# A change to a kernel

A Trainium2 kernel in Tile for eight cores. Each change is traced through the code before it is run; then its result is given, and at the end why.

## The inputs

From the reference program:

~~~python
kernel_name = 'mk_prb_d1_jaxref_r4_92fa31'
~~~

The reference program's inputs, by name, type and shape, before any split over the cores:

~~~text
L0_attn_x: bfloat16 [2, 1024, 512]
L0_attn_Wq: bfloat16 [512, 512]
L0_attn_Wk: bfloat16 [512, 512]
L0_attn_Wv: bfloat16 [512, 512]
L0_attn_Wo: bfloat16 [512, 512]
L0_ffn_router_weight: bfloat16 [8, 512]
L0_ffn_e_score_correction_bias: bfloat16 [8]
L0_ffn_gate_w: bfloat16 [8, 352, 512]
L0_ffn_up_w: bfloat16 [8, 352, 512]
L0_ffn_down_w: bfloat16 [8, 512, 352]
L0_ffn_shared_gate_w: bfloat16 [704, 512]
L0_ffn_shared_up_w: bfloat16 [704, 512]
L0_ffn_shared_down_w: bfloat16 [512, 704]
~~~

## The kernel

This version passes the check below.

~~~python
import concourse.bass as bass
from concourse import masks, mybir
BF = mybir.dt.bfloat16
F32 = mybir.dt.float32
ALU = mybir.AluOpType
ACTF = mybir.ActivationFunctionType
AX = mybir.AxisListType
GROUPS = [list(range(8))]
T = 1024
NT = 8
D = 512
KB = 4
E = 8
IE = 88
IS = 176
FH = E * IE + IS
NF = 7
HD = 32
def input_shard_spec():
    q = ("core_b", "hbm")
    return {
        "L0_attn_x": ("core_a", None, None),
        "L0_attn_Wq": (q, None),
        "L0_attn_Wk": (q, None),
        "L0_attn_Wv": (q, None),
        "L0_attn_Wo": (None, q),
        "L0_ffn_gate_w": (None, q, None),
        "L0_ffn_up_w": (None, q, None),
        "L0_ffn_down_w": (None, None, q),
        "L0_ffn_shared_gate_w": (q, None),
        "L0_ffn_shared_up_w": (q, None),
        "L0_ffn_shared_down_w": (None, q),
    }
def frows(t):
    return min(128, FH - 128 * t)
def kernel(tc, ins, outs):
    nc = tc.nc
    out = outs[0]
    x = ins["L0_attn_x"][0]
    cwD = nc.dram_tensor("cw_bounce", [E, T], BF)
    from contextlib import ExitStack
    with ExitStack() as st:
        cst = st.enter_context(tc.sbuf_pool(name="cst", bufs=1))
        big = st.enter_context(tc.sbuf_pool(name="big", bufs=1))
        wk = st.enter_context(tc.sbuf_pool(name="wk", bufs=3))
        pp = st.enter_context(tc.sbuf_pool(name="pp", bufs=4))
        ps = st.enter_context(tc.psum_pool(name="ps", bufs=1))
        def mm(shape, dt=F32, name="mm"):
            return ps.tile(shape, dt, name=name, tag="mm", bufs=4)
        def sp(shape, name="sp"):
            return ps.tile(shape, F32, name=name, tag="sp", bufs=2)
        xs = big.tile([128, NT, D], BF, name="xs")
        xv = x.rearrange("(t p) f -> p t f", p=128)
        for i in range(4):
            nc.sync.dma_start(out=xs[:, 2 * i:2 * i + 2, :], in_=xv[:, 2 * i:2 * i + 2, :])
        wT = big.tile([128, 3, KB, 128], BF, name="wT")
        for i, n in enumerate(("Wq", "Wk", "Wv")):
            nc.sync.dma_start_transpose(out=wT[:, i], in_=ins["L0_attn_" + n][:, :])
        seed = cst.tile([128, 1], F32, name="seed")
        nc.vector.memset(seed[:], 0.0)
        nc.scalar.activation(seed[:], seed[:], ACTF.Silu)
        rw = cst.tile([E, D], BF, name="rw")
        nc.scalar.dma_start(out=rw[:], in_=ins["L0_ffn_router_weight"][:, :])
        bias_b = cst.tile([128, E], BF, name="bias_b")
        nc.scalar.dma_start(out=bias_b[:], in_=ins["L0_ffn_e_score_correction_bias"][:].partition_broadcast(128))
        guT = big.tile([128, 2, KB, FH], BF, name="guT")
        for c0 in (0, E * IE // 2):
            for i, name in enumerate(("gate_w", "up_w")):
                flat = ins["L0_ffn_" + name][:, :, :].rearrange("e i d -> (e i) d")
                c1 = c0 + E * IE // 2
                nc.sync.dma_start_transpose(out=guT[:, i, :, c0:c1], in_=flat[c0:c1, :])
        for i, name in enumerate(("gate_w", "up_w")):
            nc.sync.dma_start_transpose(out=guT[:, i, :, E * IE:FH], in_=ins["L0_ffn_shared_" + name][:, :])
        woT = big.tile([128, D], BF, name="woT")
        nc.sync.dma_start_transpose(out=woT[:].unsqueeze(1), in_=ins["L0_attn_Wo"][:, :])
        dn = big.tile([128, KB, 128 * NF], BF, name="dn")
        dT = big.tile([128, NF, D], BF, name="dT")
        dw = ins["L0_ffn_down_w"]
        nc.gpsimd.memset(dn[:, :, FH:128 * NF], 0.0)
        for b in range(KB):
            nc.sync.dma_start(
                out=dn[:, b, 0:E * IE].rearrange("p (e j) -> p e j", e=E),
                in_=dw[:, 128 * b:128 * b + 128, :].rearrange("e p j -> p e j"))
        nc.sync.dma_start(out=dn[:, :, E * IE:FH],
                          in_=ins["L0_ffn_shared_down_w"][:, :].rearrange("(b p) f -> p b f", p=128))
        for b in range(KB):
            nc.sync.dma_start_transpose(out=dT[:, :, 128 * b:128 * b + 128], in_=dn[:, b, :])
        ident = cst.tile([128, 128], BF, name="ident")
        masks.make_identity(nc, ident[:])
        mhalf = cst.tile([128, NT], F32, name="mhalf")
        nc.gpsimd.memset(mhalf[:], -0.5)
        ident4 = cst.tile([128, 128], BF, name="ident4")
        nc.gpsimd.tensor_scalar(out=ident4[:], in0=ident[:], scalar1=0.25, scalar2=None, op0=ALU.mult)
        ones = cst.tile([128, 32], BF, name="ones")
        nc.vector.memset(ones[:], 1.0)
        neg1 = cst.tile([128, 128], BF, name="neg1")
        nc.vector.memset(neg1[:], -1.0)
        mA = cst.tile([128, 4, 128], BF, name="mA")
        mB = cst.tile([128, 32], BF, name="mB")
        tA = cst.tile([128, 4, 128], BF, name="tA")
        tB = cst.tile([128, 32], BF, name="tB")
        i32 = cst.tile([128, 32], BF, name="i32")
        def build_masks():
            for tl in (mA, tA):
                nc.gpsimd.memset(tl[:].rearrange("p a b -> p (a b)").bitcast(F32), 0.0)
            nc.gpsimd.memset(mB[:], -30000.0)
            nc.gpsimd.memset(tB[:], -30000.0)
            for g in range(4):
                r = slice(32 * g, 32 * g + 32)
                nc.gpsimd.affine_select(out=mB[r, :], in_=mB[r, :], pattern=[[1, 32]], compare_op=ALU.is_ge,
                                        fill=0.0, base=0, channel_multiplier=-1)
                nc.gpsimd.affine_select(out=tB[r, :], in_=tB[r, :], pattern=[[-1, 32]], compare_op=ALU.is_ge,
                                        fill=0.0, base=0, channel_multiplier=1)
            with nc.allow_low_precision("sums of a one and zeros"):
                nc.vector.tensor_reduce(out=i32[:], in_=ident[:].rearrange("p (g c) -> p c g", g=4), axis=AX.X,
                                        op=ALU.add)
            for b in range(4):
                nc.vector.tensor_copy(mA[:, b, 32 * b:32 * b + 31], i32[:, 1:32])
                nc.vector.tensor_copy(tA[:, b, 32 * b + 1:32 * b + 32], i32[:, 0:31])
                if b > 0:
                    nc.vector.tensor_copy(mA[:, b, 0:32 * b], i32[:, 0:1].broadcast_to([128, 32 * b]))
                if b < 3:
                    nc.vector.tensor_copy(tA[:, b, 32 * b + 32:128], i32[:, 31:32].broadcast_to([128, 96 - 32 * b]))
        qT = big.tile([128, T], BF, name="qT")
        kT = big.tile([128, T], BF, name="kT")
        vS = big.tile([128, NT, 128], BF, name="vS")
        mx = big.tile([128, NT, 128], BF, name="mx")
        mT = big.tile([128, T], BF, name="mT")
        order = tc.manual_schedule(engines={mybir.EngineType.PE})
        st.enter_context(order)
        rwT = cst.tile([128, KB, E], BF, name="rwT")
        def warm(n):
            pt = mm([128, 128], F32, "warm")
            for i in range(n):
                nc.tensor.matmul(pt[:], lhsT=ident[:], rhs=ident[:], start=True, stop=True)
        def router_weights():
            pt = mm([128, KB, E], BF, "pt")
            for k in range(KB):
                nc.tensor.transpose(pt[:, k, :], rw[:, 128 * k:128 * k + 128], ident[0:E, 0:E])
            nc.scalar.copy(rwT[:], pt[:])
        xnT = big.tile([128, KB, T], BF, name="xnT")
        mv = cst.tile([128, NT, 2], F32, name="mv")
        rstd = cst.tile([128, NT], F32, name="rstd")
        lg = mm([128, NT, E], F32, "lg")
        stt = cst.tile([128, NT, 6], F32, name="stt")
        xn = big.tile([128, NT, D], BF, name="xn")
        nmn = cst.tile([128, NT], F32, name="nmn")
        junk = [cst.tile([128, D], BF, name=f"junk{i}") for i in range(2)]
        RD = D ** -0.5
        def stats(t):
            nc.vector.bn_stats(stt[:, t, :], xs[:, t, :])
            nc.vector.bn_aggr(mv[:, t, :], stt[:, t, :])
        def stats_act(t):
            nc.scalar.activation(junk[0][:], xs[:, t, :], ACTF.Identity, scale=-RD / D, accum_out=nmn[:, t:t + 1])
            nc.scalar.activation(junk[1][:], xs[:, t, :], ACTF.Square, scale=RD, bias=nmn[:, t:t + 1],
                                 accum_out=mv[:, t, 1:2])
        def mean_act(t):
            nc.gpsimd.tensor_scalar(out=mv[:, t, 0:1], in0=nmn[:, t:t + 1], scalar1=-1.0 / RD, scalar2=None,
                                    op0=ALU.mult)
        def ln_rstd(a, b):
            ts = slice(a, b)
            nc.gpsimd.tensor_scalar(out=rstd[:, ts], in0=mv[:, ts, 1], scalar1=1e-5, scalar2=None, op0=ALU.add)
            nc.gpsimd.tensor_tensor(rstd[:, ts], rstd[:, ts], mhalf[:, ts], ALU.pow)
        def norm(t):
            nc.vector.tensor_scalar(out=xn[:, t, :], in0=xs[:, t, :], scalar1=mv[:, t, 0:1], scalar2=rstd[:, t:t + 1],
                                    op0=ALU.subtract, op1=ALU.mult)
        def xn_trans(t, evac=nc.scalar.copy):
            pt = mm([128, KB, 128], BF, "pt")
            for k in range(KB):
                nc.tensor.transpose(pt[:, k, :], xn[:, t, 128 * k:128 * k + 128], ident[:])
            evac(xnT[:, :, 128 * t:128 * t + 128], pt[:])
        part_qk = [sp([128, 2, 512], "qk") for _ in range(2)]
        part_v = {}
        def proj_qk(j):
            n, c = j // 2, 256 * (j % 2)
            for i in range(2):
                for k in range(KB):
                    nc.tensor.matmul(part_qk[i][:, n, c:c + 256], lhsT=wT[:, i, k, :],
                                     rhs=xnT[:, k, 256 * j:256 * j + 256], start=(k == 0), stop=(k == KB - 1))
        def evac_q(n):
            nc.scalar.mul(qT[:, 512 * n:512 * n + 512], part_qk[0][:, n, :], HD ** -0.5)
        def evac_k(n):
            nc.vector.tensor_copy(kT[:, 512 * n:512 * n + 512], part_qk[1][:, n, :])
        def proj_v(j, evac=nc.scalar.copy):
            n = j // 2
            if j % 2 == 0:
                part_v[n] = mm([128, 4, 128], F32, "vp")
            vp = part_v[n]
            for t in (2 * j, 2 * j + 1):
                for k in range(KB):
                    nc.tensor.matmul(vp[:, t % 4, :], lhsT=xnT[:, k, 128 * t:128 * t + 128],
                                     rhs=wT[:, 2, k, :], start=(k == 0), stop=(k == KB - 1))
            if j % 2:
                evac(vS[:, 4 * n:4 * n + 4, :], vp[:])
        def router(t):
            for k in range(KB):
                nc.tensor.matmul(lg[:, t, :], lhsT=xnT[:, k, 128 * t:128 * t + 128], rhs=rwT[:, k, :],
                                 start=(k == 0), stop=(k == KB - 1))
        gtie = cst.tile([128, NT, 4], F32, name="gtie")
        etie = cst.tile([128, NT, E], F32, name="etie")
        ezer = cst.tile([128, NT, E], F32, name="ezer")
        CWB = big.tile([128, NF - 1, T], BF, name="CWB")
        def tie_breaks():
            nc.gpsimd.iota(etie[:], pattern=[[0, NT], [1, E]], base=0, channel_multiplier=0,
                           allow_small_or_imprecise_dtypes=True)
            nc.gpsimd.tensor_scalar(out=gtie[:], in0=etie[:, :, 0:4], scalar1=-2.0 ** -22, scalar2=None, op0=ALU.mult)
            nc.gpsimd.tensor_scalar(out=ezer[:], in0=etie[:], scalar1=-1e-30, scalar2=None, op0=ALU.mult)
            nc.gpsimd.tensor_scalar(out=etie[:], in0=etie[:], scalar1=-2.0 ** -22, scalar2=1.0, op0=ALU.mult, op1=ALU.add)
            nc.gpsimd.memset(CWB[64:128, 5, :].bitcast(F32), 1.001937866210938)
        pend = {}
        def row_max(qt, chunks=(0, 1)):
            w = 128 * (qt + 1)
            qs = slice(128 * qt, 128 * qt + 128)
            for ci in chunks:
                c = 512 * ci
                if c >= w:
                    continue
                wc = min(512, w - c)
                diag = c + wc == w
                s = [sp([128, 2, 512], "smax") for _ in range(2)]
                for h in range(4):
                    r = slice(32 * h, 32 * h + 32)
                    nc.tensor.matmul(s[h // 2][:, h % 2, 0:wc], lhsT=qT[r, qs], rhs=kT[r, c:c + wc],
                                     start=True, stop=not diag, tile_position=(32 * h, 0))
                if diag:
                    for b in range(4):
                        for h in range(4):
                            r = slice(32 * h, 32 * h + 32)
                            o = wc - 128 + 32 * b
                            nc.tensor.matmul(s[h // 2][:, h % 2, o:o + 32], lhsT=mA[r, b, :], rhs=mB[r, :],
                                             start=False, stop=b == 3, tile_position=(32 * h, 0))
                if w <= 512:
                    dst = [mx[:, qt, 0:64:32], mx[:, qt, 64:128:32]]
                else:
                    m = wk.tile([128, 4], F32, name="mpart", bufs=4)
                    pend.setdefault(qt, []).append(m)
                    dst = [m[:, 0:2], m[:, 2:4]]
                for a in range(2):
                    nc.vector.tensor_reduce(out=dst[a], in_=s[a][:, :, 0:wc], axis=AX.X, op=ALU.max)
                if len(pend.get(qt, ())) == 2:
                    nc.vector.tensor_tensor(mx[:, qt, 0:128:32], pend[qt][0][:], pend[qt][1][:], ALU.max)
        def max_rows(q0, q1):
            pt = mm([128, 2, 128], BF, "ptm")
            for i, qt in enumerate((q0, q1)):
                nc.tensor.transpose(pt[:, i, :], mx[:, qt, :], ident[:])
            nc.vector.tensor_copy(mT[:, 128 * q0:128 * q1 + 128], pt[:].rearrange("p a b -> p (a b)"))
        ET = mybir.EngineType
        with tc.manual_schedule(engines={ET.PE, ET.DVE, ET.Activation, ET.Pool}):
            build_masks()
            nc.gpsimd.memset(mx[:].rearrange("p a b -> p (a b)").bitcast(F32), 0.0)
            warm(44)
            for t in (1, 3):
                stats_act(t)
            stats(0)
            ln_rstd(0, 1)
            stats(2)
            mean_act(1)
            ln_rstd(1, 3)
            stats(4)
            norm(0)
            norm(1)
            norm(2)
            mean_act(3)
            ln_rstd(3, 5)
            stats(5)
            ln_rstd(5, 6)
            norm(3)
            stats(7)
            norm(4)
            stats(6)
            ln_rstd(6, 8)
            norm(5)
            xn_trans(0)
            warm(4)
            xn_trans(1)
            warm(4)
            xn_trans(2)
            proj_qk(0)
            xn_trans(3)
            router_weights()
            proj_v(0)
            proj_qk(1)
            xn_trans(4)
            norm(6)
            norm(7)
            proj_v(1)
            xn_trans(5)
            evac_q(0)
            for t in range(4):
                router(t)
            xn_trans(6, nc.vector.tensor_copy)
            evac_k(0)
            proj_qk(2)
            xn_trans(7)
            proj_v(2)
            for t in range(4, NT):
                router(t)
            proj_qk(3)
            evac_q(1)
            evac_k(1)
            proj_v(3)
            tie_breaks()
        R3 = [128, NT, E]
        score = cst.tile(R3, F32, name="score")
        nc.scalar.activation(score[:], lg[:], ACTF.Tanh, scale=0.5)
        nc.vector.tensor_scalar(out=score[:], in0=score[:], scalar1=0.5, scalar2=0.5, op0=ALU.mult, op1=ALU.add)
        sfc = cst.tile(R3, F32, name="sfc")
        nc.vector.tensor_tensor(sfc[:], score[:], bias_b[:].unsqueeze(1).broadcast_to(R3), ALU.add)
        sft = cst.tile(R3, F32, name="sft")
        nc.vector.tensor_tensor(sft[:], sfc[:], etie[:], ALU.mult)
        def top2(v, n, nm):
            sh = [128, NT, n]
            m1 = wk.tile([128, NT], F32, name=nm + "m1")
            nc.vector.tensor_reduce(out=m1[:], in_=v[:], axis=AX.X, op=ALU.max)
            o1 = wk.tile(sh, F32, name=nm + "o1")
            nc.vector.tensor_tensor(o1[:], v[:], m1[:].unsqueeze(2).broadcast_to(sh), ALU.is_equal)
            nc.vector.scalar_tensor_tensor(out=o1[:], in0=o1[:], scalar=-3e38, in1=v[:], op0=ALU.mult, op1=ALU.add)
            m2 = wk.tile([128, NT], F32, name=nm + "m2")
            nc.vector.tensor_reduce(out=m2[:], in_=o1[:], axis=AX.X, op=ALU.max)
            sl = wk.tile(sh, F32, name=nm + "s")
            nc.vector.tensor_tensor(sl[:], v[:], m2[:].unsqueeze(2).broadcast_to(sh), ALU.is_ge)
            return sl
        gsum = cst.tile([128, NT, 4], F32, name="gsum")
        sv = sfc[:].rearrange("p t (g s) -> p t g s", s=2)
        nc.vector.tensor_tensor(gsum[:], sv[:, :, :, 0], sv[:, :, :, 1], ALU.add)
        gab = cst.tile([128, NT, 4], F32, name="gab")
        nc.vector.scalar_tensor_tensor(out=gab[:], in0=gsum[:], scalar=-1.0, in1=gsum[:], op0=ALU.mult, op1=ALU.max)
        nc.vector.tensor_tensor(gab[:], gab[:], gtie[:], ALU.mult)
        nc.vector.tensor_tensor(gsum[:], gsum[:], gab[:], ALU.add)
        gsel = top2(gsum, 4, "g")
        msk = cst.tile(R3, F32, name="msk")
        nc.vector.tensor_tensor(msk[:].rearrange("p t (g s) -> p t g s", s=2),
                                sft[:].rearrange("p t (g s) -> p t g s", s=2),
                                gsel[:].unsqueeze(3).broadcast_to([128, NT, 4, 2]), ALU.mult)
        nc.vector.tensor_tensor(msk[:], msk[:], ezer[:], ALU.add)
        esel = top2(msk, E, "e")
        wsel = cst.tile(R3, F32, name="wsel")
        nc.vector.tensor_tensor(wsel[:], score[:], esel[:], ALU.mult)
        wsum = cst.tile([128, NT], F32, name="wsum")
        nc.vector.tensor_reduce(out=wsum[:], in_=wsel[:], axis=AX.X, op=ALU.add)
        nc.vector.tensor_scalar(out=wsum[:], in0=wsum[:], scalar1=1e-20, scalar2=None, op0=ALU.add)
        wrec = cst.tile([128, NT], F32, name="wrec")
        nc.vector.reciprocal(wrec[:], wsum[:])
        cw = cst.tile([128, E, NT], BF, name="cw")
        nc.vector.scalar_tensor_tensor(out=cw[:].rearrange("p e t -> p t e"), in0=wsel[:], scalar=2.5,
                                       in1=wrec[:].unsqueeze(2).broadcast_to(R3), op0=ALU.mult, op1=ALU.mult)
        def spread_weights():
            pt = mm([64, 128], BF, "ptc")
            nc.tensor.transpose(pt[:], cw[:].rearrange("p e t -> p (e t)"), ident[:])
            cwT = cst.tile([64, 128], BF, name="cwT")
            nc.vector.tensor_copy(cwT[:], pt[:])
            nc.sync.dma_start(out=cwD.rearrange("e (t p) -> (e t) p", p=128), in_=cwT[:])
            for t in range(NF - 1):
                f = 128 * t
                while f < min(128 * t + 128, E * IE):
                    e = f // IE
                    f2 = min((e + 1) * IE, 128 * t + 128)
                    nc.sync.dma_start(out=CWB[f - 128 * t:f2 - 128 * t, t, :],
                                      in_=cwD[e:e + 1, :].broadcast_to([f2 - f, T]))
                    f = f2
        hT = big.tile([128, NF, T], BF, name="hT")
        def ffn_up(t, n, pool):
            r = frows(t)
            cs = slice(512 * n, 512 * n + 512)
            gu = []
            for i in range(2):
                g = mm([128, 512], F32, "gu")
                for k in range(KB):
                    nc.tensor.matmul(g[0:r, :], lhsT=guT[:, i, k, 128 * t:128 * t + r], rhs=xnT[:, k, cs],
                                     start=(k == 0), stop=(k == KB - 1))
                gu.append(g)
            a = wk.tile([128, 512], BF, name="sil", bufs=4)
            nc.scalar.activation(a[0:r, :], gu[0][0:r, :], ACTF.Silu)
            if pool:
                b = wk.tile([128, 512], BF, name="ub", bufs=3)
                nc.scalar.copy(b[:], gu[1][:])
                nc.gpsimd.tensor_tensor(hT[:, t, cs], a[:], b[:], ALU.mult)
            else:
                nc.vector.tensor_tensor(hT[0:r, t, cs], a[0:r, :], gu[1][0:r, :], ALU.mult)
        chunks = [(0, 0), (1, 0), (2, 0), (3, 0), (4, 0), (4, 1), (5, 0), (5, 1), (6, 0), (6, 1), (7, 0), (7, 1)]
        extra = {3: spread_weights, 6: lambda: max_rows(0, 1), 7: lambda: max_rows(2, 3), 10: lambda: max_rows(4, 5),
                 13: lambda: max_rows(6, 7)}
        up = [(t, n) for n in range(2) for t in range(NF)]
        unweighted = []
        for i, (t, n) in enumerate(up):
            ffn_up(t, n, i in (0, 1, 2, 4, 8, 10, 11))
            if t < NF - 1:
                unweighted.append((t, slice(512 * n, 512 * n + 512)))
            if i < len(chunks):
                row_max(chunks[i][0], (chunks[i][1],))
            if i in extra:
                extra[i]()
            if i >= 3:
                for tw, cs in unweighted:
                    nc.gpsimd.tensor_tensor(hT[:, tw, cs], hT[:, tw, cs], CWB[:, tw, cs], ALU.mult)
                unweighted = []
        pTs, pOs, oTs = {}, {}, {}
        def scores_t(blk, jp):
            q0 = 256 * blk
            pT = pTs[blk, jp] = pp.tile([128, 4, 512], BF, name="pT", bufs=4)
            diag = jp == blk
            s = [sp([128, 2, 512], "sT") for _ in range(2)]
            rows = [slice(32 * h, 32 * h + 32) for h in range(4)]
            kj = [slice(256 * jp, 256 * jp + 128), slice(256 * jp + 128, 256 * jp + 256)]
            def o(h, a, b):
                return s[h // 2][:, h % 2, a:b]
            for h in range(4):
                m = mT[32 * h:32 * h + 1, q0:q0 + 256]
                if diag:
                    rhs = m.rearrange("p (a b) -> p a b", a=2).unsqueeze(2).broadcast_to([1, 2, 2, 128])
                    dst = s[h // 2][:, h % 2, :].rearrange("p (a c b) -> p a c b", a=2, c=2)
                else:
                    rhs = m.unsqueeze(1).broadcast_to([1, 2, 256])
                    dst = s[h // 2][:, h % 2, :].rearrange("p (a b) -> p a b", a=2)
                nc.tensor.matmul(dst, lhsT=neg1[32 * h:32 * h + 1, :], rhs=rhs, start=True, stop=False,
                                 tile_position=(32 * h, 0))
            c0 = 128 if diag else 0
            for h in range(4):
                nc.tensor.matmul(o(h, c0, c0 + 256), lhsT=kT[rows[h], kj[0]], rhs=qT[rows[h], q0:q0 + 256],
                                 start=False, stop=False, tile_position=(32 * h, 0))
            for h in range(4):
                nc.tensor.matmul(o(h, c0 + 256, 512), lhsT=kT[rows[h], kj[1]], rhs=qT[rows[h], q0 + c0:q0 + 256],
                                 start=False, stop=not diag, tile_position=(32 * h, 0))
            if diag:
                for off in (128, 384):
                    for b in range(4):
                        for h in range(4):
                            c = off + 32 * b
                            nc.tensor.matmul(o(h, c, c + 32), lhsT=tA[rows[h], b, :], rhs=tB[rows[h], :],
                                             start=False, stop=off == 384 and b == 3, tile_position=(32 * h, 0))
            for a in range(2):
                nc.scalar.activation(pT[:, 2 * a:2 * a + 2, c0:512], s[a][:, :, c0:512], ACTF.Exp)
        open_y, done, ready, ychs = {}, [], set(), {}
        YS = 288
        def down_gen():
            for tt in range(NT):
                if tt < NT - 1:
                    y = mm([128, D], F32, "y")
                    parts = [(y[:], slice(0, D))]
                else:
                    y = [sp([128, 2, 512], "y") for _ in range(2)]
                    parts = [(y[0][:, 0, 0:YS], slice(0, YS)), (y[1][:, 0, 0:D - YS], slice(YS, D))]
                open_y[tt] = parts
                for t in range(NF):
                    r = frows(t)
                    for o, cs in parts:
                        nc.tensor.matmul(o, lhsT=hT[0:r, t, 128 * tt:128 * tt + 128], rhs=dT[0:r, t, cs],
                                         start=(t == 0), stop=False)
                    if t == NF - 1 and tt < NT - 2:
                        done.append(tt)
                    yield
                if tt >= NT - 2:
                    for o, cs in parts:
                        nc.tensor.matmul(o, lhsT=ident4[:], rhs=xs[:, tt, cs], start=False, stop=False)
                    yield
        downs = down_gen()
        def project(tt):
            blk, half = tt // 2, tt % 2
            if half == 0:
                ychs[blk] = wk.tile([128, 2, D], BF, name="ych", bufs=2)
            (y, _), = open_y.pop(tt)
            nc.tensor.matmul(y, lhsT=oTs[blk][:, 128 * half:128 * half + 128], rhs=woT[:], start=False, stop=True)
            nc.vector.scalar_tensor_tensor(out=ychs[blk][:, half, :], in0=xs[:, tt, :], scalar=0.25, in1=y,
                                           op0=ALU.mult, op1=ALU.add)
            if half == 1:
                scatter(blk)
                todo.append((reduce, blk))
        def fill(n):
            for _ in range(n):
                if done and done[0] // 2 in ready:
                    project(done.pop(0))
                elif len(done) < 2:
                    next(downs, None)
        def pv(blk, jp):
            pT = pTs[blk, jp]
            if jp == 0:
                pOs[blk] = [mm([128, 256], F32, "po") for _ in range(2)]
            nj = 2 * blk + 2
            for den in (1, 0):
                for j in (2 * jp, 2 * jp + 1):
                    a = 128 if j == nj - 1 else 0
                    c = 256 * (j % 2) + (128 if jp == blk else 0)
                    for h in range(4):
                        nc.tensor.matmul(pOs[blk][den][32 * h:32 * h + 32, a:256],
                                         lhsT=ones[:] if den else vS[:, j, 32 * h:32 * h + 32],
                                         rhs=pT[:, h, c:c + 256 - a],
                                         start=(j == 0), stop=(j == nj - 1), tile_position=(0, 32 * h))
            if jp == blk:
                rc = wk.tile([128, 256], F32, name="rc", bufs=2)
                oT = oTs[blk] = wk.tile([128, 256], BF, name="oT", bufs=2)
                halves = [slice(128 * half, 128 * half + 128) for half in range(2)]
                for group in [halves] if blk < 3 else [[hs] for hs in halves]:
                    for hs in group:
                        nc.vector.reciprocal(rc[:, hs], pOs[blk][1][:, hs])
                    for hs in group:
                        nc.vector.tensor_tensor(oT[:, hs], pOs[blk][0][:, hs], rc[:, hs], ALU.mult)
        recvs, fins = {}, {}
        for blk in range(3):
            recvs[blk] = big.tile([128, 8, 2, 64], BF, name=f"recv{blk}")
            fins[blk] = big.tile([128, 2, 2, 8, 64], BF, name=f"fin{blk}")
        for half in range(2):
            recvs['l', half] = big.tile([128, 8, 64], BF, name=f"recvl{half}")
            fins['l', half] = big.tile([128, 2, 8, 64], BF, name=f"finl{half}")
        def send(i, dst, src, **pattern):
            inc = cc.remote_dma_broadcast_einops(dst[:], src[:], remote_sem=cc.sems[i], **pattern)
            cc.wait_inc(cc.sems[i], inc, acquire=[dst[:]])
        def scatter(blk):
            send(2 * blk, recvs[blk], ychs[blk], rearrange="R p t (S f) -> S p R t f")
        def reduce(blk):
            red = wk.tile([128, 2, 2, 64], BF, name="red", bufs=2)
            rv = recvs[blk][:].rearrange("p (b r) t f -> p b r t f", b=2)
            t2 = wk.tile([128, 2, 2, 2, 64], F32, name="t2", bufs=2)
            eng = nc.vector if blk == 2 else nc.gpsimd
            eng.tensor_tensor(t2[:], rv[:, :, 0:2], rv[:, :, 2:4], ALU.add)
            eng.tensor_tensor(red[:], t2[:, :, 0], t2[:, :, 1], ALU.add)
            send(2 * blk + 1, fins[blk], red, repeat="R p b t f -> S p b t R f")
        def store(blk):
            for b in range(2):
                nc.sync.dma_start(
                    out=out[b, 256 * blk:256 * blk + 256].rearrange("(t p) f -> p t f", p=128),
                    in_=fins[blk][:, b].rearrange("p t r f -> p t (r f)"))
        def last_project(half):
            tt = NT - 2 + half
            ych = ychs[tt, 'l'] = wk.tile([128, D], BF, name="ychl", bufs=2)
            for i, (y, cs) in enumerate(open_y[tt]):
                nc.tensor.matmul(y, lhsT=oTs[3][:, 128 * half:128 * half + 128], rhs=woT[:, cs], start=False, stop=True)
                if half == 0 or i == 1:
                    nc.scalar.copy(ych[:, cs], y)
                else:
                    nc.vector.tensor_copy(ych[:, cs], y)
        def last_scatter(half):
            send(6 + half, recvs['l', half], ychs[NT - 2 + half, 'l'], rearrange="R p (S f) -> S p R f")
        def last_gather(half):
            red = wk.tile([128, 2, 64], BF, name="redl", bufs=2)
            rv = recvs['l', half][:].rearrange("p (b r) f -> p b r f", b=2)
            t2 = wk.tile([128, 2, 2, 64], F32, name="t2l", bufs=2)
            nc.vector.tensor_tensor(t2[:], rv[:, :, 0:2], rv[:, :, 2:4], ALU.add)
            nc.vector.tensor_tensor(red[:], t2[:, :, 0], t2[:, :, 1], ALU.add)
            send(8 + half, fins['l', half], red, repeat="R p b f -> S p b R f")
        def last_store(half):
            r0 = T - 256 + 128 * half
            (nc.sync, nc.scalar)[half].dma_start(
                out=out[:, r0:r0 + 128].rearrange("b p f -> p b f"),
                in_=fins['l', half][:].rearrange("p b r f -> p b (r f)"))
        st.enter_context(tc.manual_schedule(engines={mybir.EngineType.PE, mybir.EngineType.DVE}))
        cc = st.enter_context(tc.collective(
            replica_groups=GROUPS, sems=10, shared_outs=[b[:] for b in [*recvs.values(), *fins.values()]]))
        rounds = [(b, j) for b in range(4) for j in range(b + 1)]
        ydown = [8, 4, 8, 6, 6, 5, 7, 6, 3, 3, 8]
        todo = []
        for i in range(len(rounds) + 1):
            now, todo = todo, []
            if i < len(rounds):
                scores_t(*rounds[i])
            n = ydown[i]
            if i > 0:
                blk, jp = rounds[i - 1]
                if jp == 0 and blk > 0:
                    ready.add(blk - 1)
                    fill(2)
                    n -= 2
                pv(blk, jp)
            if i == len(rounds):
                fill(n - 4)
                last_project(0)
                last_scatter(0)
                n = 4
            fill(n)
            for f, blk in now:
                f(blk)
                if f is reduce:
                    todo.append((store, blk))
        last_project(1)
        last_scatter(1)
        for f in (last_gather, last_store):
            for half in range(2):
                f(half)
        for f, blk in todo:
            f(blk)
~~~

## The check

Each version is built for the chip and then run in the instruction-level simulator with its race detector on. The run must end, and the outputs must be finite and agree with the reference within bounds. A version can fail by a data race, a semaphore race, a deadlock, NaN or inf, wrong values, a read of memory that it has not written, or a refusal by the build. The simulator fills memory that was never written with NaN and refuses most reads of bytes that still belong to an earlier tile. Tile gives a tile its slot at its first write; tiles of one tag take their slots in the order in which the code first writes them, while other ready work may be reordered; a deadlock over slots is found when the kernel is built.

## Change 1, to the kernel above

~~~diff
--- before.py
+++ after.py
@@ -126,7 +126,7 @@
         vS = big.tile([128, NT, 128], BF, name="vS")
         mx = big.tile([128, NT, 128], BF, name="mx")
         mT = big.tile([128, T], BF, name="mT")
-        order = tc.manual_schedule(engines={mybir.EngineType.PE})
+        order = tc.manual_schedule(engines={mybir.EngineType.PE, mybir.EngineType.Pool})
         st.enter_context(order)
         rwT = cst.tile([128, KB, E], BF, name="rwT")
         def warm(n):
@@ -348,7 +348,7 @@
             pt = mm([64, 128], BF, "ptc")
             nc.tensor.transpose(pt[:], cw[:].rearrange("p e t -> p (e t)"), ident[:])
             cwT = cst.tile([64, 128], BF, name="cwT")
-            nc.vector.tensor_copy(cwT[:], pt[:])
+            nc.scalar.copy(cwT[:], pt[:])
             nc.sync.dma_start(out=cwD.rearrange("e (t p) -> (e t) p", p=128), in_=cwT[:])
             for t in range(NF - 1):
                 f = 128 * t
@@ -369,31 +369,32 @@
                     nc.tensor.matmul(g[0:r, :], lhsT=guT[:, i, k, 128 * t:128 * t + r], rhs=xnT[:, k, cs],
                                      start=(k == 0), stop=(k == KB - 1))
                 gu.append(g)
-            a = wk.tile([128, 512], BF, name="sil", bufs=4)
+            a = wk.tile([128, 512], BF, name="sil", bufs=6)
             nc.scalar.activation(a[0:r, :], gu[0][0:r, :], ACTF.Silu)
             if pool:
-                b = wk.tile([128, 512], BF, name="ub", bufs=3)
+                b = wk.tile([128, 512], BF, name="ub", bufs=6)
                 nc.scalar.copy(b[:], gu[1][:])
                 nc.gpsimd.tensor_tensor(hT[:, t, cs], a[:], b[:], ALU.mult)
             else:
                 nc.vector.tensor_tensor(hT[0:r, t, cs], a[0:r, :], gu[1][0:r, :], ALU.mult)
         chunks = [(0, 0), (1, 0), (2, 0), (3, 0), (4, 0), (4, 1), (5, 0), (5, 1), (6, 0), (6, 1), (7, 0), (7, 1)]
-        extra = {3: spread_weights, 6: lambda: max_rows(0, 1), 7: lambda: max_rows(2, 3), 10: lambda: max_rows(4, 5),
+        extra = {2: spread_weights, 6: lambda: max_rows(0, 1), 7: lambda: max_rows(2, 3), 10: lambda: max_rows(4, 5),
                  13: lambda: max_rows(6, 7)}
         up = [(t, n) for n in range(2) for t in range(NF)]
         unweighted = []
         for i, (t, n) in enumerate(up):
-            ffn_up(t, n, i in (0, 1, 2, 4, 8, 10, 11))
+            if i in extra:
+                extra[i]()
+            ffn_up(t, n, i in (0, 1, 2, 3, 4, 5, 6, 8, 10))
             if t < NF - 1:
                 unweighted.append((t, slice(512 * n, 512 * n + 512)))
             if i < len(chunks):
                 row_max(chunks[i][0], (chunks[i][1],))
-            if i in extra:
-                extra[i]()
-            if i >= 3:
-                for tw, cs in unweighted:
-                    nc.gpsimd.tensor_tensor(hT[:, tw, cs], hT[:, tw, cs], CWB[:, tw, cs], ALU.mult)
-                unweighted = []
+            for tw, cs in unweighted[:2 if i > 6 else 1] if i > 4 else []:
+                nc.gpsimd.tensor_tensor(hT[:, tw, cs], hT[:, tw, cs], CWB[:, tw, cs], ALU.mult)
+                unweighted.remove((tw, cs))
+        for tw, cs in unweighted:
+            nc.gpsimd.tensor_tensor(hT[:, tw, cs], hT[:, tw, cs], CWB[:, tw, cs], ALU.mult)
         pTs, pOs, oTs = {}, {}, {}
         def scores_t(blk, jp):
             q0 = 256 * blk
~~~

### Trace

1. The hunks in diff order:
 - The outer `manual_schedule` set gains `Pool`.
 - The `cwT` evacuation moves from VectorE to ScalarE: a PSUM `ptc` tile (tag "mm") into SBUF `cwT`.
 - Tag "sil" goes from 4 to 6 slots and "ub" from 3 to 6, each slot [128, 512] BF.
 - `extra` moves `spread_weights` from key 3 to 2, and the extras now run before `ffn_up(t, n, …)` of the trip.
 - The pool set changes from (0,1,2,4,8,10,11) to (0,1,2,3,4,5,6,8,10).
 - The weighting of `hT` by `CWB` is spread over trips with a slice of `unweighted`, and a closing loop is added.

2. Does Pool in program order close a cycle? Pool emission in the FFN section is:
 - the products of trips 0 to 4;
 - at trip 5 its product, then the weighting of (0,0);
 - at trip 6 its product, then the weighting of (1,0).

 The first weighting needs `CWB`, which needs the `cwD` DMAs, then `cwT`, then the transpose, then `cw`. The `cw` chain runs on VectorE and ScalarE from `lg`, `etie`, `gtie` and `ezer`. `tie_breaks()` emits those three on Pool earlier, inside the inner schedule. No link of that chain waits on a later Pool instruction, so it closes.

3. Do the slots of "sil" and "ub" add a wait that turns back? Trips 0 to 5 take six "sil" slots and six "ub" slots. Trip 6 takes a seventh of each, which needs the release by `nc.gpsimd.tensor_tensor(hT[:, t, cs], a[:], b[:], ALU.mult)` of trip 0. That is the first Pool instruction of the section and needs only its own `a` and `b`. No cycle arises. Growth is 2 KiB plus 3 KiB per partition. The `big` pool adds to 118528 bytes, `pp` to 16 KiB, and the `wk` and `cst` tiles to some tens of KiB at most. The total is well short of the roughly 208 KiB usable.

4. Is the `cwT` copy legal? `nc.scalar.copy(cwT[:], pt[:])` reads 64 partitions of a BF PSUM tile and writes SBUF. The Trainium skill's PSUM page lets ScalarE read PSUM in any dtype at a multiple of its element size. The transpose writes all of `pt[:]`, [64, 128], from `cw` flattened to 64 columns. Closed.

5. Do the moved extras read data before it is written?
 - Trip 2, `spread_weights`: `cw` is emitted above the loop.
 - Trip 6, `max_rows(0, 1)`: `row_max` of tiles 0 and 1 ran at trips 0 and 1.
 - Trip 7, tiles 2 and 3: trips 2 and 3.
 - Trip 10, tiles 4 and 5: chunks at trips 4 to 7.
 - Trip 13, tiles 6 and 7: trips 8 to 11.

 All are in place. The "mm" order around trip 2 is two `gu` tiles of trip 0, two of trip 1, `ptc`, then two of trip 2. `ptc` takes the slot of a trip 0 tile, released by `Silu`, which waits for nothing later. Closed.

6. Does the weighting loop miss or repeat a pair? The slice is a copy, so `unweighted.remove` during iteration is safe.
 - i=5: (0,0). i=6: (1,0).
 - i=7: (2,0),(3,0). i=8: (4,0),(5,0).
 - i=9: (0,1),(1,1). i=10: (2,1),(3,1).
 - i=11: (4,1). i=12: (5,1). i=13: none.

 That is 12 pairs, each once and each after its `ffn_up`. The last loop finds nothing. Rows 64 to 127 of `CWB[:, 5]` come from the memset in `tie_breaks`, and rows 64 to 127 of t=5 are the shared part, since E * IE = 704 = 640 + 64. Closed.

7. Is the pool branch right for every new trip? `up` has n outer and t inner, so trip i has t = i mod 7. The old set gives t = 0, 1, 2, 4, 1, 3, 4. The new set gives t = 0, 1, 2, 3, 4, 5, 6, 1, 3. Trip 6 has t = 6, which the pool branch never saw before.
 - FH = 8 * 88 + 176 = 880, so `frows(6)` is min(128, 880 - 768) = 112.
 - The matmuls write `g[0:r, :]`, partitions 0 to 111 of each PSUM tile.
 - `nc.scalar.activation(a[0:r, :], gu[0][0:r, :], ACTF.Silu)` writes partitions 0 to 111 of `a`.
 - `nc.scalar.copy(b[:], gu[1][:])` then reads all 128 partitions of `gu[1]`.
 - `nc.gpsimd.tensor_tensor(hT[:, t, cs], a[:], b[:], ALU.mult)` reads all 128 partitions of `a`.

 No instruction writes partitions 112 to 127 of this `gu[1]` or of this `a`.

8. Could anything have filled those rows under these names? The matmul has 112 stationary columns (`128 * t:128 * t + r`). The PSUM page says the inactive partitions of a written quadrant get their bit set with the data untouched, so no value of this tile lands there. The "mm" tag has four slots, and by trip 6 at least a dozen `gu` tiles have passed through it, so rows 112 to 127 hold bytes of an earlier tile. The `sil` tile of trip 6 is the seventh in six slots, so its rows 112 to 127 likewise hold an earlier `sil`. The other branch guards this with `a[0:r, :]` and `gu[1][0:r, :]`; the pool branch has no `0:r`. The question of step 7 stays open as a real fault.

9. Would the damage reach an output? The down projection reads `hT[0:r, t, …]` with r = 112 for t = 6, and t = 6 is not weighted, so rows 112 to 127 of `hT` are never consumed. The values would therefore be harmless. The check, however, refuses the read itself when the bytes still belong to an earlier tile. This happens on every schedule, because the uncovered rows do not depend on order.

10. Trips 3 and 5, also new on Pool, have r = 128: `frows(5)` is min(128, 240) = 128. Trip 11 moves to VectorE, which reads `gu[1][0:r, :]` fully written. Trip 13 (t = 6) is not in the set. No further fault there.

11. One fault is found and it is certain: at trip 6 the ScalarE copy of `gu[1][:]` reads 16 partitions that this tile never wrote and that hold a previous tile's data, followed by the Pool read of `a[:]`. The reordering, slots and weighting trace clean. The forecast is a refusal for reading stale or unwritten memory, first at the `ub` copy of t = 6, n = 0.

Verdict before the run: it reads memory that it has not written, or goes out of bounds (chance of passing: 4 in 100).

### Result

The version read memory that it had not written, or went out of bounds.

~~~text
concourse.bass_interp.WorkerFailure: Worker process crashed during simulation: 1 (exit code 1), 2 (exit code 1), 3 (exit code 1), 4 (exit code 1), 5 (exit code 1), 6 (exit code 1), 7 (exit code 1), 8 (exit code 1)
Worker 1 raised RuntimeError: Attempt to read data for psum tensor gu_765 (id: 45) accessed memory that's potentially conflicting with
- gu_714 (line 49, id: 39)
(The other workers' errors are in this exception's `raised`, and on stderr.)
~~~

## Trying a fix

Steps 7, 8 and 11 of the trace found this fault: `gu_765` is the `gu[1]` of trip 6, t = 6, whose full-height `nc.scalar.copy(b[:], gu[1][:])` reaches rows 112 to 127, where bytes of the earlier tile `gu_714` still stand. The pool branch has to keep to `0:r` as the other branch does, in the copy and in the product.

~~~diff
--- before.py
+++ after.py
@@ -374,6 +374,6 @@
             if pool:
                 b = wk.tile([128, 512], BF, name="ub", bufs=6)
-                nc.scalar.copy(b[:], gu[1][:])
-                nc.gpsimd.tensor_tensor(hT[:, t, cs], a[:], b[:], ALU.mult)
+                nc.scalar.copy(b[0:r, :], gu[1][0:r, :])
+                nc.gpsimd.tensor_tensor(hT[0:r, t, cs], a[0:r, :], b[0:r, :], ALU.mult)
             else:
                 nc.vector.tensor_tensor(hT[0:r, t, cs], a[0:r, :], gu[1][0:r, :], ALU.mult)
~~~

With `0:r` in both lines, trip 6 reads only the 112 rows that its matmuls, `Silu` and copy write, and the down projection reads `hT[0:r, t, …]`, so nothing lacks a value. All other pool trips have r = 128 and stay the same. No slot or byte is added. The remaining risk is a fault the early stop hid: a slot deadlock is excluded because the build completed, but a later race or a wrong value is not. Chance of passing: 90 in 100.

The patched version passed the check.

The run confirms that bounding the copy and the product by `0:r` ends the refusal, and no later race or wrong value shows; the patched version was not run on a chip. The patch cures the fault, adds no order and keeps the whole change. The two bounded lines were not tested apart. No other place needs mending: the vector branch already has its `0:r`.

## Why change 1 failed

The deciding rule is the stated check: most reads of bytes that still belong to an earlier tile are refused, this ScalarE copy's among them, whether or not the values are used later. The old pool set gave t = 0, 1, 2, 4, 1, 3, 4, all with 128 rows, and that protected the full-height lines.

On a chip the outputs would be unharmed by the code: `dT[0:r, t, cs]` and `hT[0:r, …]` take only 112 rows, and t = 6 is never weighted. That is not run.

The trace in hindsight. Steps 7 and 8 decided it: 112 written partitions against a 128-partition read, in a slot used before. The message confirms an earlier owner, as step 8 argued. Recounted: 118528 bytes in `big`, 2 KiB plus 3 KiB of growth, 12 weighted pairs, and the t values of both sets all hold. The doubts closed in steps 2 to 6, over Pool order, slots, the ScalarE `cwT` copy, moved extras and weighting, are settled for the simulator by the patched version, which keeps those lines. The full read of `a`, named beside the first fault, is absent there.

To carry over. When a change to an index set sends a new loop trip into another branch, compute that trip's row count and compare it with every full-tile slice in the branch. Here the last FFN tile has 112 rows, and only the other branch bounded its reads by `0:r`.
